# A change to a kernel

A Trainium2 kernel in raw Bass. Each change is traced through the code before it is run; then its result is given, and at the end why.

## The inputs

From the reference program:

~~~python
kernel_name = 'mk_xattn_ffn_d1_seqx_r4_dd53a2'
~~~

The reference program's inputs, by name, type and shape:

~~~text
x: float32 [16, 100, 256]
ctx_1024: float32 [16, 361, 256]
L0_xattn_q_w: float32 [256, 256]
L0_xattn_q_b: float32 [256]
L0_xattn_k_w: float32 [256, 256]
L0_xattn_k_b: float32 [256]
L0_xattn_v_w: float32 [256, 256]
L0_xattn_v_b: float32 [256]
L0_xattn_o_w: float32 [256, 256]
L0_xattn_o_b: float32 [256]
L0_ffn_router_w: float32 [8, 256]
L0_ffn_gate_w: float32 [8, 1024, 256]
L0_ffn_up_w: float32 [8, 1024, 256]
L0_ffn_down_w: float32 [8, 256, 1024]
~~~

## The kernel

This version passes the check below. Parts that the changes do not touch are left out, as marked.

~~~python
from contextlib import ExitStack
import numpy as np
import concourse.bass as bass
from concourse import mybir
F32 = mybir.dt.float32
F32R = mybir.dt.float32r
BF16 = mybir.dt.bfloat16
I32 = mybir.dt.int32
U32 = mybir.dt.uint32
ALU = mybir.AluOpType
ACT = mybir.ActivationFunctionType
AX = mybir.AxisListType
B, S, D = 16, 100, 256
H, DH, WINDOW = 16, 16, 64
E, FF, TOPK = 8, 1024, 2
EPS = 1e-5
TOK = B * S
P = 128
DC = D // P
HC = H // DC
FC = FF // P
NPAIR = B // 2
PT = 2 * S
QH = 4
NQ = 2 * H // QH
GRP = 4
ROWS = 112
TILE = GRP * ROWS
MAXT = -(-TOK // TILE)
REGION = (MAXT + 1) * TILE
RW = D + 1
# ... lines 32 to 34 left out
WC = WT // 2
# ... lines 36 to 39 left out
C_ID, C_TRI, C_ONE, C_MASK = 0, 128, 256, 384
# ... lines 41 to 46 left out
C_ALL = C_LT + (E + 1) * E
def shape_constants():
# ... lines 49 to 61 left out
    for n, (t, scale) in enumerate(((cos, DH ** -0.5), (sin, DH ** -0.5), (cos, 1), (sin, 1))):
# ... lines 63 to 69 left out
    rows = (np.arange(B)[None, :] * S + p[:, None]).astype(np.int32)
    pads = np.zeros((TILE, RW), np.float32)
    pads[:, D:] = (TOK + np.arange(TILE, dtype=np.int32))[:, None].view(np.float32)
    col = np.arange(TILE)
    slot = np.broadcast_to(col % ROWS * GRP + col // ROWS + 1, (S, TILE)).astype(np.float32)
    return c, rows, pads, np.ascontiguousarray(slot)
def build(nc, x, ctxT, wT, bT, brow, rwT, ffw, consts, rownum, padrows, slotno, out):
    ctx = ExitStack()
    with ctx:
# ... lines 79 to 82 left out
        def sem(name):
            return ctx.enter_context(nc.semaphore(name))
# ... lines 85 to 88 left out
        cst = sb("cst", [P, C_ALL])
        rows_sb = sb("rows_sb", [P, B], I32)
        ident = cst[:, C_ID:C_ID + P]
        ident_bf = sb("ident_bf", [P, P], BF16)
        tri_bf = sb("tri_bf", [P, P], BF16)
        ones_bf = sb("ones_bf", [P, P], BF16)
        mask_bf = sb("mask_bf", [P, QH, S], BF16)
        attb = sb("attb", [P, 2, DC])
        biasrow = sb("biasrow", [S, 2, D])
        rw_sb = sb("rw_sb", [P, DC, E])
        eps_exp = sb("eps_exp", [P, 2])
        x_all = sb("x_all", [S, B, D])
# ... lines 101 to 108 left out
        mv2 = sb("mv2", [S, 2, 2])
        ve2 = sb("ve2", [S, 2])
        rstd2 = sb("rstd2", [S, 2])
        xrow = sb("xrow", [S, 2, 2, RW])
        logits = sb("logits", [S, 2, E])
        top = sb("top", [S, NPAIR, 2, E])
        topi = sb("topi", [S, 2, E], U32)
        choice = sb("choice", [S, TOPK, 2])
        sel = sb("sel", [S, NPAIR, TOPK * 2, E])
        delta = sb("delta", [S, 2, TOPK, 2])
        etop = sb("etop", [S, 2, TOPK, 2])
        esum = sb("esum", [S, 2])
        erec = sb("erec", [S, 2])
        wtop = sb("wtop", [S, TOPK, 2])
        wsel = sb("wsel", [S, TOPK * 2, E])
        whalf = sb("whalf", [S, 2, E])
        chosen = sb("chosen", [S, 2, E], BF16)
        before = sb("before", [S, 3, E], BF16)
        place = sb("place", [S, 2, E])
        placed = sb("placed", [S, TOPK * 2, E])
        dest = sb("dest", [S, TOPK * 2])
        desti = sb("desti", [S, 2, TOPK * 2], U32)
        wacc = sb("wacc", [S, E])
        credit = sb("credit", [1, 4])
        table = sb("table", [1, 1])
        cnt = sb("cnt", [P, E])
        cnt1 = sb("cnt1", [P, E])
        crec = sb("crec", [P, E])
        meanw = sb("meanw", [P, E])
# ... lines 138 to 148 left out
        slot_sb = att_sb("slot_sb", [S, TILE])
        here = att_sb("here", [S, 2])
        onehot = att_sb("onehot", [S, 2, TILE], F32R)
        xr_hi = att_sb("xr_hi", [S, 2, 2, D], F32R)
        xr_lo = att_sb("xr_lo", [S, 2, 2, D], F32R)
        minus_one = att_sb("minus_one", [S, 2])
        attw = att_sb("attw", [P, 4, DC, D])
        ctx_all = att_sb("ctx_all", [P, DC, TOK])
        xn = att_sb("xn", [S, 2, D])
# ... lines 158 to 163 left out
        v_sb = att_sb("v_sb", [S, 2, 2, D])
# ... lines 165 to 177 left out
        x_hi = sb("x_hi", [P, DC, TILE], F32R)
        x_lo = sb("x_lo", [P, DC, TILE], F32R)
        act = sb("act", [P, 2, TILE])
        h_sb = sb("h_sb", [P, 2, TILE])
        h_hi = sb("h_hi", [P, FC, TILE], F32R)
        h_lo = sb("h_lo", [P, FC, TILE], F32R)
        y_sb = sb("y_sb", [ROWS, GRP, D])
        b_small = bank("b_small")
        b_proj = bank("b_proj")
        b_o = bank("b_o")
        b_s = [bank(f"b_s{n}") for n in range(3)]
        b_pt = bank("b_pt")
        b_pv = bank("b_pv")
        b_gate = [b_s[0], b_s[1]]
        b_up = [b_s[2], b_pt]
        b_xt = [b_proj, b_pv]
        b_y = [b_o, b_small]
# ... lines 195 to 200 left out
        def wpart(w):
            return (w[:, 0:WT].rearrange("p (c f) -> p c f", c=DC),
                    w[:, WT:2 * WT].rearrange("p (c f) -> p c f", c=DC),
                    w[:, 2 * WT:3 * WT].rearrange("p (f d) -> p f d", d=D))
# ... lines 205 to 231 left out
        s_pTc = sem("s_pTc")
# ... lines 233 to 239 left out
        s_x2 = sem("s_x2")
        s_out = sem("s_out")
        s_pad = sem("s_pad")
        s_var2 = sem("s_var2")
        s_rstd2 = sem("s_rstd2")
        s_xr = sem("s_xr")
# ... lines 246 to 249 left out
        s_dl = sem("s_dl")
        s_et = sem("s_et")
        s_ch = sem("s_ch")
        s_rk = sem("s_rk")
        s_rkc = sem("s_rkc")
        s_dest = sem("s_dest")
# ... lines 256 to 261 stand in the diff
        s_hot = sem("s_hot")
        s_placed6 = sem("s_placed6")
        s_wpair = sem("s_wpair")
        s_cnt = sem("s_cnt")
        s_wsum = sem("s_wsum")
        s_mean = sem("s_mean")
# ... lines 268 to 275 left out
        s_xhi = sem("s_xhi")
# ... lines 277 to 293 left out
        def _(sp):
            def load_rows(n, lo, hi):
                sp.dma_start(ctx_all[:, :, lo * PT:hi * PT], ctxT[:, :, lo * PT:hi * PT]).then_inc(s_ctx[n], 16)
                sp.dma_start(x_all[:, 2 * lo:2 * hi, :], x[2 * lo:2 * hi].rearrange("b s d -> s b d")
                             ).then_inc(s_x[n], 16)
            load_rows(0, 0, 1)
            sp.dma_start(cst[:, :], consts).then_inc(s_cst, 16)
            load_rows(1, 1, 2)
            sp.dma_start(out[TOK:TOK + TILE, :], padrows[:, 0:D]).then_inc(s_pad, 16)
            def key_blocks(i):
                sp.wait_ge(s_krot, i + 1)
                if i >= 2:
                    sp.wait_ge(s_s, NQ * (i - 1))
# ... lines 307 to 312 left out
            def store_x2(i):
                sp.wait_ge(s_x2, i + 1)
                sp.dma_start(out[tokens(i), :].rearrange("(b s) d -> s b d", b=2),
                             x_all[:, 2 * i:2 * i + 2, :]).then_inc(s_out, 16)
# ... lines 317 to 319 left out
            for i in pairs:
                if i + 1 < NPAIR:
                    key_blocks(i + 1)
                if i == 1:
                    sp.dma_start(slots[0:TILE, :], padrows).then_inc(s_pre, 16)
                    sp.dma_start(slot_sb[:, :], slotno).then_inc(s_slot, 16)
                if i >= 1:
                    store_x2(i - 1)
            for q in s_scat:
                sp.wait_ge(q, 16 * TOPK * 2 * (NPAIR // 2 - 1))
            sp.dma_start(xin[:, :, :].rearrange("p g w -> p (g w)"),
                         slots[0:TILE, :].rearrange("(p g) w -> p (g w)", g=GRP)).then_inc(s_early, 16)
            store_x2(NPAIR - 1)
            def write_tail(e):
                n = sp.value_load(counti[0:1, e:e + 1], min_val=0, max_val=TOK)
                row = nc.s_assert_within(n + e * REGION, 0, E * REGION - TILE)
                sp.dma_start(slots[bass.ds(row, TILE), :].rearrange("(p g) w -> p (g w)", g=GRP),
# ... lines 337 to 341 left out
            for e in range(E):
                lo = sp.value_load(first[0:1, e:e + 1], min_val=0, max_val=MAXTILES)
                hi = sp.value_load(first[0:1, e + 1:e + 2], min_val=0, max_val=MAXTILES)
                if e == 0:
                    for q in s_scat:
                        sp.wait_ge(q, 16 * TOPK * 2 * (NPAIR // 2))
                    sp.wait_ge(s_xt[DC - 1], 2)
                sp.wait_ge(s_tails[e % 2], 16 * (e // 2 + 1))
                with sp.Fori(lo, hi) as t:
                    sp.wait_ge(s_xt[DC - 1], t + 1)
                    sp.wait_ge(s_id, t + 1)
                    row = nc.s_assert_within(e * REGION + (t - lo) * TILE, 0, E * REGION - TILE)
                    sp.dma_start(xin[:, :, :].rearrange("p g w -> p (g w)"),
                                 slots[bass.ds(row, TILE), :].rearrange("(p g) w -> p (g w)", g=GRP)
# ... lines 356 to 362 left out
            sp.dma_start(xin[:, :, :].rearrange("p g w -> p (g w)"),
                         slots[0:TILE, :].rearrange("(p g) w -> p (g w)", g=GRP)).then_inc(s_in, 16)
# ... lines 365 to 369 left out
        def _(pe):
            def quad(n):
                return n // (H // QH), n % (H // QH)
            def scores(i, n):
                N = NQ * i + n
# ... lines 375 to 389 left out
            def probs_transpose(N):
                pe.wait_ge(s_p, N + 1)
                if N:
                    pe.wait_ge(s_pTc, N)
                for h in range(QH):
                    m = pe.transpose(b_pt[0:S, h * S:(h + 1) * S], probs[:, N % 3, h, :], ident[0:S, 0:S])
                m.then_inc(s_pT, 1)
            def values(N):
                i, n = divmod(N, NQ)
                b, s = quad(n)
                c = s * QH // HC
                pe.wait_ge(s_pTc, N + 1)
# ... lines 402 to 412 left out
            def xn_transpose(i):
# ... lines 414 to 417 left out
                small_free()
                for b in range(2):
                    for c in range(DC):
                        m = pe.transpose(b_small[:, (2 * c + b) * S:(2 * c + b + 1) * S],
                                         xn[:, b, c * P:(c + 1) * P], ident[0:S, 0:S])
                m.then_inc(s_xnT, 1)
                small_use(s_xnTc, i + 1)
            last_small = []
            def small_free():
                if last_small:
                    pe.wait_ge(*last_small[0])
            def small_use(s, v):
                last_small[:] = [(s, v)]
            def project(i, w, rhs, done):
# ... lines 432 to 435 left out
                m.then_inc(done, 1)
# ... lines 437 to 449 left out
            def v_project(i):
                pe.wait_ge(s_qc, i + 1)
                for b in range(2):
                    for k in range(DC):
                        t = i * PT + b * S
                        m = pe.matmul(b_proj[0:S, b * D:(b + 1) * D], ctx_all[:, k, t:t + S], wv[:, k, :],
                                      start=(k == 0), stop=(k == DC - 1))
                m.then_inc(s_v, 1)
            def den_transpose(r):
                pe.wait_ge(s_rx, r + 1)
                small_free()
                for c in range(DC):
                    m = pe.transpose(b_small[:, c * S:(c + 1) * S],
                                     rdenx[:, c * HC:(c + 1) * HC, :].rearrange("p h d -> p (h d)"),
                                     ident[0:S, 0:S])
                m.then_inc(s_rT, 1)
                small_use(s_rTc, r + 1)
            def o_project(r):
                i, b = divmod(r, 2)
                pe.wait_ge(s_att, r + 1)
                if b == 0 and i:
                    pe.wait_ge(s_x2, i)
                for k in range(DC):
                    m = pe.matmul(b_o[0:S, b * D:(b + 1) * D], att[:, b, k, :], wo[:, k, :],
# ... lines 474 to 485 stand in the diff
                pe.wait_ge(s_x2Tc, i + 1)
                small_free()
                for b in range(2):
                    for c in range(DC):
                        m = pe.matmul(b_small[0:S, b * E:(b + 1) * E], xn2T[:, b, c, :], rw_sb[:, c, :],
                                      start=(c == 0), stop=(c == DC - 1))
                m.then_inc(s_lg, 1)
                small_use(s_lgc, i + 1)
            def ranks(i):
                pe.wait_ge(s_ch, i + 1)
                small_free()
# ... lines 497 to 502 stand in the diff
            def warm(count):
                for _ in range(count):
                    pe.matmul(b_s[0][0:S, 0:QH * S], ident_bf[0:S, 0:S], mask_bf[0:S].rearrange("p h s -> p (h s)"),
                              start=True, stop=True)
            def early_tile():
                pe.wait_ge(s_early, 16)
                for c in range(DC):
                    for g in range(GRP):
                        pe.matmul(b_xt[c][:, g * ROWS:(g + 1) * ROWS], xin[:, g, c * P:(c + 1) * P],
                                  ident[0:ROWS, 0:ROWS], is_transpose=True, start=(g == 0), stop=False,
                                  skip_group_check=True)
            def late_rows(i):
# ... lines 515 to 521 stand in the diff
                                          start=False, stop=(last and b == 1 and rows is xr_lo),
                                          skip_group_check=True)
                        if last and b == 1:
                            m.then_inc(s_xt[c], 1)
                if not last:
                    m.then_inc(s_placed6, 1)
            for i in range(-1, NPAIR + 2):
                cur, nxt, prv, old = 0 <= i < NPAIR, i + 1 < NPAIR, 0 <= i - 1 < NPAIR, 0 <= i - 2
                for n in range(NQ):
                    N = NQ * i + n
                    for m in ((N - 4,) if n % 4 == 0 else (N - 3,) if n % 4 == 2 else ()):
                        if 0 <= m < NQ * NPAIR:
# ... lines 534 to 552 left out
                    if 0 <= N - 2 < NQ * NPAIR:
# ... lines 554 to 566 left out
                    if n % 4 in (0, 1) and 0 <= N - 3 < NQ * NPAIR:
                        values(N - 3)
                    if n == 2 and i == NPAIR:
                        warm(2)
                    if n == 2 and 0 <= i - 2 < NPAIR:
                        route_logits(i - 2)
                    if n == 2 and i == NPAIR:
# ... lines 574 to 588 stand in the diff
                    for g in range(GRP):
                        m = pe.transpose(b_xt[c][:, g * ROWS:(g + 1) * ROWS], xin[:, g, c * P:(c + 1) * P],
                                         ident[0:ROWS, 0:ROWS])
                    m.then_inc(s_xt[c], 1)
            def hidden(par, t, f):
                cols = slice(f * P, (f + 1) * P)
                for which, banks, done in ((0, b_gate, s_gate), (1, b_up, s_up)):
                    wh, wl = wpart(w_hi[par])[which], wpart(w_lo[par])[which]
# ... lines 597 to 606 stand in the diff
                if f == 0:
                    pe.wait_ge(s_y, 2 * t + 2)
                wh, wl = wpart(w_hi[par])[2], wpart(w_lo[par])[2]
                for g in groups:
                    o = b_y[g // 2][0:ROWS, g % 2 * D:(g % 2 + 1) * D]
                    for k, (left, right) in enumerate(((h_hi, wh), (h_hi, wl), (h_lo, wh))):
                        m = pe.matmul(o, left[:, f, g * ROWS:(g + 1) * ROWS], right[:, f, :],
                                      start=(f == 0 and k == 0 and g % 2 == 0), stop=(f == FC - 1 and k == 2),
                                      skip_group_check=True)
                    if f == FC - 1 and g % 2:
                        m.then_inc(s_down, 1)
            def block(t, par, last):
                for f in range(FC):
                    if f >= 2:
                        pe.wait_ge(s_h, FC * t + f - 1)
                    if f == FC - 1 and not last:
# ... lines 623 to 626 left out
                for f in range(FC - 3, FC - 1):
                    project_down(par, t, f, range(3))
                project_down(par, t, FC - 1, range(2))
                for f in range(FC - 3, FC - 1):
                    project_down(par, t, f, (3,))
                project_down(par, t, FC - 1, range(2, GRP))
                if last:
# ... lines 634 to 642 left out
        def _(act_e):
# ... lines 644 to 651 left out
            def evac_proj(i, which, ready, done):
                a.wait_ge(ready, i + 1)
                if i >= 1:
                    a.wait_ge(s_krot if which else s_qrot, i)
                for c in range(DC):
                    m = nc.scalar.activation(proj[:, which, 2 * c:2 * c + 2, :],
                                             b_proj[:, c * PT:(c + 1) * PT].rearrange("p (b s) -> p b s", b=2),
                                             ACT.Identity, bias=attb[:, which, c:c + 1])
                m.then_inc(done, 1)
            def den_copy(r):
# ... lines 662 to 664 left out
                nc.scalar.copy(rdenT[:, :, :].rearrange("p c s -> p (c s)"),
                               b_small[:, 0:DC * S]).then_inc(s_rTc, 1)
            def xn_copy(i):
# ... lines 668 to 670 left out
                nc.scalar.copy(xnT[:, :, :].rearrange("p c t -> p (c t)"),
                               b_small[:, 0:DC * PT]).then_inc(s_xnTc, 1)
            def x2_copy(i):
                a.wait_ge(s_x2T, i + 1)
                if i >= 1:
                    a.wait_ge(s_lg, i)
                nc.scalar.copy(xn2T[:, :, :, :].rearrange("p b c s -> p (b c s)"),
                               b_small[:, 0:DC * PT]).then_inc(s_x2Tc, 1)
            def top_exponentials(i):
                a.wait_ge(s_dl, i + 1)
# ... lines 681 to 686 stand in the diff
            def weights_high(e, par, k):
                a.wait_ge(s_raw[k], 16 * (e + 2))
                cols = slice(k * WC, (k + 1) * WC)
                nc.scalar.copy(w_hi[1 - par][:, cols], w_raw[:, cols]).then_inc(s_whi, 1)
            a.wait_ge(s_wk, 32)
            for i in range(-1, NPAIR + 2):
                cur, nxt, prv = 0 <= i < NPAIR, i + 1 < NPAIR, 0 <= i - 1 < NPAIR
                for n in range(NQ):
                    N = NQ * i + n
# ... lines 696 to 699 left out
                    if 0 <= N - 2 < NQ * NPAIR:
                        M = N - 2
                        a.wait_ge(s_pT, M + 1)
                        if M >= 3:
                            a.wait_ge(s_pv, M - 2)
                        nc.scalar.copy(probsT[:, M % 3].rearrange("p h s -> p (h s)"),
                                       b_pt[0:S, 0:QH * S]).then_inc(s_pTc, 1)
                    if n == 5 and 0 <= i - 2 < NPAIR:
# ... lines 708 to 717 stand in the diff
                                        ffw[0][:, k * WC:(k + 1) * WC]).then_inc(s_raw[k], 16)
                    if cur:
                        a.wait_ge(s_max, N + 1)
                        if N >= 3:
                            a.wait_ge(s_pT, N - 2)
# ... lines 723 to 725 left out
                        for h in range(QH):
                            k = n % 4 * QH + h
                            m = nc.scalar.activation(probs[:, N % 3, h, :], b_s[N % 3][0:S, h * S:(h + 1) * S],
                                                     ACT.Exp, bias=negmax[:, N % 4, h:h + 1],
                                                     accum_out=psums[:, r % 2, k:k + 1])
                        m.then_inc(s_p, 1)
                    if n == 2 and 0 <= i - 2 < WCH:
                        weights_high(-1, 1, i - 2)
                    if n == 1 and nxt:
                        xn_copy(i + 1)
                    if n == (0 if i < 0 else 1) and nxt:
# ... lines 737 to 742 stand in the diff
                    nc.scalar.copy(x_hi[:, c, :], b_xt[c][:, 0:TILE]).then_inc(s_xhi, 1)
            def silu(t, f):
                a.wait_ge(s_gate, FC * t + f + 1)
                nc.scalar.activation(act[:, f % 2, :], b_gate[f % 2][:, 0:TILE], ACT.Silu).then_inc(s_act, 1)
            def hidden_high(t, f):
                a.wait_ge(s_h, FC * t + f + 1)
# ... lines 749 to 753 left out
            def take_output(t, e):
                a.wait_ge(s_idnow, t + 1)
                a.wait_ge(s_mean, 1)
                for n in range(GRP // 2):
                    a.wait_ge(s_down, 2 * t + n + 1)
                    nc.scalar.activation(y_sb[:, 2 * n:2 * n + 2, :].rearrange("p g d -> p (g d)"),
                                         b_y[n][0:ROWS, :], ACT.Copy, scale=meanw[0:ROWS, e:e + 1]
                                         ).then_inc(s_y, 1)
            def step(t, e, par, split, again):
                for f in range(FC):
                    silu(t, f)
                    hidden_high(t, f)
                    if split and f < WCH:
                        weights_high(e, par, f)
                    if split and again and 1 <= f <= WCH:
# ... lines 769 to 771 left out
                a.wait_ge(s_up, FC * (t + 1))
# ... lines 773 to 785 left out
            nc.scalar.activation(table[:, :], cst[0:1, C_ONE:C_ONE + 1], ACT.Silu)
# ... lines 787 to 793 left out
        def _(v):
            V = nc.vector
            links = [0]
            def link(ins):
                links[0] += 1
                ins.then_inc(dve, 1)
                v.wait_ge(dve, links[0])
            def bc(ap, shape):
                return ap.to_broadcast(shape)
            link(V.memset(before[:, :, :], 0.0))
            def norm_stats(src, st, m, done):
# ... lines 805 to 808 left out
                for b in range(2):
                    ins = V.bn_aggr(m[:, b, :], st[:, b, :])
                ins.then_inc(done, 1)
            def xn_stats(i):
                v.wait_ge(s_x[min(i, 2)], 16)
                norm_stats(x_all[:, 2 * i:2 * i + 2, :], stats, mv, s_var)
            def xn_write(i):
# ... lines 816 to 818 left out
                for b in range(2):
                    ins = V.tensor_scalar(xn[:, b, :], x_all[:, 2 * i + b, :], mv[:, b, 0:1], rstd[:, b:b + 1],
                                          ALU.subtract, ALU.mult)
                ins.then_inc(s_xn, 1)
            rope = cst[:, C_ROPE:C_ROPE + 4 * S].rearrange("p (t s) -> p t s", t=4)
            def rotate(i, which, ready, o, done):
                v.wait_ge(ready, i + 1)
                src, sw = proj[:, which], swap[:, which]
                link(V.stream_shuffle(sw, src, [p ^ (DH // 2) for p in range(32)]))
                V.tensor_tensor(src, src, bc(rope[:, 2 * which:2 * which + 1, :], [P, 2 * DC, S]), ALU.mult)
                link(V.tensor_tensor(sw, sw, bc(rope[:, 2 * which + 1:2 * which + 2, :], [P, 2 * DC, S]), ALU.mult))
                V.tensor_tensor(o, src, sw, ALU.add).then_inc(done, 1)
# ... lines 831 to 835 left out
            def q_rotate(i):
                if i >= 2:
                    v.wait_ge(s_s, NQ * (i - 1))
                rotate(i, 0, s_qc, qrot[:, i % 2], s_qrot)
            def v_write(i):
                v.wait_ge(s_v, i + 1)
                if i >= 2:
                    v.wait_ge(s_pv, NQ * (i - 1))
                V.tensor_tensor(v_sb[:, i % 2], b_proj[0:S, 0:2 * D].rearrange("p (b d) -> p b d", b=2),
                                bc(biasrow[:, 0:1, :], [S, 2, D]), ALU.add).then_inc(s_vc, 1)
            def den(r):
                v.wait_ge(s_p, 4 * r + 4)
                link(V.reciprocal(rden[:, r % 2, :], psums[:, r % 2, :]))
                if r:
                    v.wait_ge(s_rT, r)
                V.tensor_copy(rdenx[:, :, :], bc(rden[:, r % 2, :].unsqueeze(2), [S, H, DH])).then_inc(s_rx, 1)
            def attend(r):
# ... lines 853 to 856 left out
                V.scalar_tensor_tensor(out=ev0[:, :, :], in0=pv[:, :, 0, :], scalar=cst[:, C_PAR:C_PAR + 1],
                                       in1=rdenT[:, :, :], op0=ALU.mult, op1=ALU.mult)
                link(V.scalar_tensor_tensor(out=ev1[:, :, :], in0=pv[:, :, 1, :],
                                            scalar=cst[:, C_PAR + 1:C_PAR + 2],
                                            in1=rdenT[:, :, :], op0=ALU.mult, op1=ALU.mult))
                if r >= 2:
                    v.wait_ge(s_o, r - 1)
                V.tensor_tensor(att[:, b], ev0[:, :, :], ev1[:, :, :], ALU.add).then_inc(s_att, 1)
            def residual(i):
                v.wait_ge(s_o, 2 * i + 2)
                xs = x_all[:, 2 * i:2 * i + 2, :]
                v.wait_ge(s_xob, i + 1)
                ins = V.tensor_tensor(xs, b_o[0:S, 0:2 * D].rearrange("p (b d) -> p b d", b=2), xs, ALU.add)
# ... lines 870 to 875 stand in the diff
                    v.wait_ge(s_scat[i % 2], 16 * TOPK * 2 * (i // 2))
                for b in range(2):
                    V.tensor_copy(xrow[:, i % 2, b, D:RW].bitcast(I32), rows_sb[0:S, 2 * i + b:2 * i + b + 1])
                    ins = V.tensor_scalar(xrow[:, i % 2, b, 0:D], x_all[:, 2 * i + b, :], mv2[:, b, 0:1],
                                          rstd2[:, b:b + 1], ALU.subtract, ALU.mult)
                ins.then_inc(s_xr, 1)
            def choose(i):
                v.wait_ge(s_lg, i + 1)
                V.tensor_copy(logits[:, :, :].rearrange("p b e -> p (b e)"), b_small[0:S, 0:2 * E]).then_inc(s_lgc, 1)
                v.wait_ge(s_lgc, i + 1)
                for b in range(2):
                    V.max(top[:, i, b, :], logits[:, b, :]).then_inc(dve, 1)
                    links[0] += 1
                v.wait_ge(dve, links[0])
                for b in range(2):
                    V.max_index(topi[:, b, :], top[:, i, b, :], logits[:, b, :]).then_inc(dve, 1)
                    links[0] += 1
            def choose_masks(i):
# ... lines 894 to 903 stand in the diff
                link(V.tensor_tensor(before[:, 1, :], before[:, 0, :], chosen[:, 0, :], ALU.add))
                V.tensor_tensor(before[:, 2, :], before[:, 1, :], chosen[:, 1, :], ALU.add).then_inc(s_ch, 1)
            def places(i):
                v.wait_ge(s_rk, i + 1)
                V.tensor_tensor(place[:, :, :], b_small[0:S, 0:2 * E].rearrange("p (b e) -> p b e", b=2),
                                bc(cst[0:S, C_BASE:C_BASE + E].unsqueeze(1), [S, 2, E]), ALU.add
                                ).then_inc(s_rkc, 1)
                v.wait_ge(s_rkc, i + 1)
            def destinations(i):
                m = sel[:, i]
                for k in range(TOPK):
                    ins = V.tensor_tensor(placed[:, 2 * k:2 * k + 2, :], m[:, 2 * k:2 * k + 2, :], place[:, :, :], ALU.mult)
                link(ins)
                link(V.tensor_reduce(dest[:, :], placed[:, :, :], AX.X, ALU.add))
# ... lines 918 to 942 stand in the diff
                V.tensor_tensor(w_lo[1 - par][:, cols], w_raw[:, cols], w_hi[1 - par][:, cols],
                                ALU.subtract).then_inc(s_wlo, 1)
            for n, free in enumerate((s_xt[DC - 1], s_id, s_y, s_y)):
                V.memset(credit[:, n:n + 1], 0.0).then_inc(free, 1)
            xn_stats(0)
            v.wait_ge(s_cst, 16)
            V.tensor_copy(ident_bf[:, :], cst[:, C_ID:C_ID + P]).then_inc(s_setup, 1)
            V.tensor_copy(tri_bf[:, :], cst[:, C_TRI:C_TRI + P]).then_inc(s_setup, 1)
            V.tensor_copy(ones_bf[:, :], cst[:, C_ONE:C_ONE + P]).then_inc(s_setup, 1)
            V.tensor_copy(mask_bf[:, :, :],
                          bc(cst[:, C_MASK:C_MASK + S].unsqueeze(1), [P, QH, S])).then_inc(s_setup, 1)
            for i in range(-1, NPAIR + 2):
                cur, nxt, prv, old = 0 <= i < NPAIR, i + 1 < NPAIR, 0 <= i - 1 < NPAIR, 0 <= i - 2
                for n in range(NQ):
                    N = NQ * i + n
# ... lines 958 to 964 left out
                                        b_s[N % 3][0:S, 0:QH * S].rearrange("p (h s) -> p h s", h=QH),
                                        AX.X, ALU.max, negate=True).then_inc(s_max, 1)
                    if n == 0 and nxt:
                        xn_write(i + 1)
                    if n == 1 and prv:
# ... lines 970 to 982 stand in the diff
                        k_rotate(i + 1)
                    if n == 2 and 0 <= i - 2 < NPAIR:
# ... lines 985 to 992 stand in the diff
                        residual(i - 1)
                    if n == 5 and cur:
                        den(2 * i)
                    if n == 5 and 0 <= i - 2 < NPAIR - 2:
                        places(i - 2)
# ... lines 998 to 1003 left out
                        rows_write(i - 1)
                    if n == 7 and nxt:
                        if i < 0:
                            v.wait_ge(s_w, 16 * 5)
# ... lines 1008 to 1017 stand in the diff
            link(V.tensor_tensor(upto[:, :, :], bc(ntile[:, :].unsqueeze(1), [1, E + 1, E]),
                                 cst[0:1, C_LT:C_ALL].rearrange("p (j e) -> p j e", e=E), ALU.mult))
            link(V.tensor_reduce(first_f[:, :], upto[:, :, :], AX.X, ALU.add))
            V.scalar_tensor_tensor(out=plan[:, :], in0=first_f[:, 1:E + 1], scalar=float(1 << FIELD),
                                   in1=first_f[:, 0:E], op0=ALU.mult, op1=ALU.add)
            V.tensor_copy(first[:, :], first_f[:, :]).then_inc(s_first, 1)
            V.tensor_copy(counti[:, :], cnt[0:1, :]).then_inc(s_tail, 1)
            def x_low(t):
                for c in range(DC):
                    v.wait_ge(s_xhi, DC * t + c + 1)
                    V.tensor_tensor(x_lo[:, c, :], b_xt[c][:, 0:TILE], x_hi[:, c, :], ALU.subtract).then_inc(s_xlo, 1)
            def take_ids(t):
                v.wait_ge(s_in, 16 * (t + 1))
                V.tensor_copy(idnext[:, :], xin[:, :, D:RW].rearrange("p g w -> p (g w)").bitcast(I32)
                              ).then_inc(s_id, 1)
            def gated(t, f):
                v.wait_ge(s_up, FC * t + f + 1)
                v.wait_ge(s_act, FC * t + f + 1)
                V.tensor_tensor(h_sb[:, f % 2, :], b_up[f % 2][:, 0:TILE], act[:, f % 2, :], ALU.mult).then_inc(s_h, 1)
            def hidden_low(t, f):
                v.wait_ge(s_hhi, FC * t + f + 1)
                V.tensor_tensor(h_lo[:, f, :], h_sb[:, f % 2, :], h_hi[:, f, :], ALU.subtract).then_inc(s_hlo, 1)
            def step(t, e, par, split):
                for f in range(FC):
                    gated(t, f)
# ... lines 1043 to 1049 stand in the diff
                        take_ids(t + 1)
                x_low(t + 1)
            def expert(e, par):
                lo, hi, end = tiles_of(v, e)
                step(lo, e, par, True)
                with v.If(end - lo), v.Fori(lo + 1, hi) as t:
                    step(t, e, par, False)
            def last_expert(e, par):
                lo, hi, _ = tiles_of(v, e)
# ... lines 1059 to 1064 stand in the diff
            v.wait_ge(s_wsum, 1)
            V.tensor_tensor(meanw[:, :], b_o[:, 0:E], crec[:, :], ALU.mult).then_inc(s_mean, 1)
            for e in range(E - 1):
                expert(e, e % 2)
            last_expert(E - 1, 1)
        @block.gpsimd
        def _(g):
            G = nc.gpsimd
            G.memset(eps_exp[:, :], -0.5).then_inc(s_zero, 1)
            G.memset(minus_one[:, :], -1.0).then_inc(s_zero, 1)
            G.memset(kblk[:, :, :, :, :].rearrange("p a c h t -> p (a c h t)"), 0.0).then_inc(s_zero, 1)
            ps = [0]
            def inverse_deviation(i, var, m, v_e, o, done, used):
# ... lines 1078 to 1080 left out
                G.tensor_scalar(v_e[:, :], m[:, :, 1], EPS, None, ALU.add).then_inc(pool_self, 1)
                ps[0] += 1
                g.wait_ge(pool_self, ps[0])
                G.tensor_tensor(o[:, :], v_e[:, :], eps_exp[0:S, :], ALU.pow).then_inc(done, 1)
            def pool_link(ins):
                ins.then_inc(pool_self, 1)
                ps[0] += 1
                g.wait_ge(pool_self, ps[0])
            def weight_sums(i):
                g.wait_ge(s_et, i + 1)
                et = etop[:, i % 2]
                pool_link(G.tensor_tensor(esum[:, :], et[:, 0, :], et[:, 1, :], ALU.add))
# ... lines 1093 to 1101 stand in the diff
                    G.tensor_tensor(wacc[:, :], wacc[:, :], whalf[:, 1, :], ALU.add).then_inc(s_wpair, 1)
# ... lines 1103 to 1108 stand in the diff
                    g.wait_ge(s_pre, 16)
                if i == NPAIR - 2:
                    g.wait_ge(s_early, 16)
                for c in columns:
                    G.indirect_dma_start(slots, bass.IndirectOffsetOnAxis(desti[:, i % 2, c:c + 1], 0),
                                         xrow[:, i % 2, c % 2, :], None).then_inc(s_scat[i % 2], 16)
            g.wait_ge(s_zero, 3)
            for i in range(-1, NPAIR + 2):
                if i + 1 < NPAIR:
# ... lines 1118 to 1122 left out
                    xs = x_all[:, 2 * i + 2:2 * i + 4, :]
                    G.tensor_tensor(xs, xs, biasrow[:, 1:2, :].to_broadcast([S, 2, D]), ALU.add).then_inc(s_xob, 1)
                if 0 <= i - 1 < NPAIR:
                    inverse_deviation(i - 1, s_var2, mv2, ve2, rstd2, s_rstd2, s_xr)
                if 0 <= i - 2 < NPAIR - 2:
                    scatter(i - 2)
                if i + 2 < NPAIR:
# ... lines 1130 to 1138 stand in the diff
            g.wait_ge(s_out, 16 * NPAIR)
            g.wait_ge(s_mean, 1)
            total = g.value_load(first[0:1, E:E + 1], min_val=1, max_val=MAXTILES)
            with g.Fori(0, total) as t:
                taken, added = g.to_reg(t + 2), g.to_reg(16 * GRP * (t + 1))
# ... lines 1144 to 1146 left out
                G.tensor_copy(idnow[:, :], idnext[:, :]).then_inc(s_idnow, 1)
                g.wait_ge(s_first, 1)
                g.wait_ge(s_idnow, copied)
                for n in range(GRP):
# ... lines 1151 to 1153 left out
                    G.indirect_dma_start(out, bass.IndirectOffsetOnAxis(idnow[:, n:n + 1], 0), y_sb[:, n, :], None,
                                         bounds_check=TOK + TILE - 1, oob_is_err=True,
                                         compute_op=ALU.add).then_inc(s_add, 16)
                g.wait_ge(s_first, 1)
                g.wait_ge(s_add, added)
def kernel(**inputs):
# ... lines 1160 to 1171 left out
    brow = np.ascontiguousarray(np.broadcast_to(np.stack([arr(f"L0_xattn_{n}_b") for n in "vo"]), (S, 2, D)))
# ... lines 1173 to 1181 left out
    out = nc.dram_tensor("out_0", (TOK + TILE, D), F32, kind="ExternalOutput").ap()
    build(nc, *args, out)
    r = _run(nc, [{f"in_{k}": a for k, a in host.items()}], core_ids=[0])
    return r.results[0]["out_0"][:TOK].reshape(B, S, D)
~~~

## The check

Each version is built for the chip and then run in the instruction-level simulator with its race detector on. The run must end, and the outputs must be finite and agree with the reference within bounds. A version can fail by a data race, a semaphore race, a deadlock, NaN or inf, wrong values, a read of memory that it has not written, or a refusal by the build. The simulator fills memory that was never written with NaN and refuses most reads of bytes that still belong to an earlier tile.

## Change 1, to the kernel above

~~~diff
--- before.py
+++ after.py
@@ -256,6 +256,10 @@
         s_scat = [sem(f"s_scat{i}") for i in range(2)]
         s_pre = sem("s_pre")
         s_slot = sem("s_slot")
+        s_xc = sem("s_xc")
+        s_here = sem("s_here")
+        s_abs = sem("s_abs")
+        s_hotA = sem("s_hotA")
         s_early = sem("s_early")
         s_xrh = sem("s_xrh")
         s_xrl = sem("s_xrl")
@@ -474,12 +478,16 @@
                                   start=(k == 0), stop=(k == DC - 1))
                 m.then_inc(s_o, 1)
             def x2_transpose(i):
-                pe.wait_ge(s_xr, i + 1)
+                if i == NPAIR - 1:
+                    pe.wait_ge(s_xc, 1)
+                else:
+                    pe.wait_ge(s_xr, i + 1)
                 small_free()
                 for b in range(2):
+                    rows = xn[:, b] if i == NPAIR - 1 else xrow[:, i % 2, b]
                     for c in range(DC):
                         m = pe.transpose(b_small[:, (2 * b + c) * S:(2 * b + c + 1) * S],
-                                         xrow[:, i % 2, b, c * P:(c + 1) * P], ident[0:S, 0:S])
+                                         rows[:, c * P:(c + 1) * P], ident[0:S, 0:S])
                 m.then_inc(s_x2T, 1)
                 small_use(s_x2Tc, i + 1)
             def route_logits(i):
@@ -497,6 +505,13 @@
                 o = b_small[0:S, 0:2 * E]
                 pe.matmul(o, tri_bf[0:S, 0:S], chosen[:, :, :].rearrange("p b e -> p (b e)"),
                           start=True, stop=False)
+                if i == NPAIR - 1:
+                    pe.matmul(o[:, E:2 * E], ones_bf[0:S, 0:S], chosen[:, 0, :],
+                              start=False, stop=False)
+                    pe.matmul(o, ones_bf[0:S, 0:S], before[:, 0:1, :].to_broadcast([S, 2, E]),
+                              start=False, stop=True).then_inc(s_rk, 1)
+                    small_use(s_rkc, i + 1)
+                    return
                 pe.matmul(o, ones_bf[0:S, 0:S], before[:, 0:2, :].rearrange("p b e -> p (b e)"),
                           start=False, stop=True).then_inc(s_rk, 1)
                 small_use(s_rkc, i + 1)
@@ -515,7 +530,10 @@
                 last = i == NPAIR - 1
                 pe.wait_ge(s_xrl, i - NPAIR + 3)
                 for b in range(2):
-                    pe.wait_ge(s_hot, 2 * (i - NPAIR + 2) + b + 1)
+                    if last and b == 0:
+                        pe.wait_ge(s_hot, 1)
+                    else:
+                        pe.wait_ge(s_hotA, 3 if last else b + 1)
                     for c in range(DC):
                         for rows in (xr_hi, xr_lo):
                             m = pe.matmul(b_xt[c][:, 0:TILE], rows[:, i % 2, b, c * P:(c + 1) * P], onehot[:, b, :],
@@ -574,15 +592,18 @@
                         warm(1)
                     if n == 2 and i == NPAIR + 1:
                         late_rows(NPAIR - 2)
-            pe.wait_ge(s_ch, NPAIR)
-            small_free()
-            pe.matmul(b_small[:, 0:E], ones_bf[0:S, :], before[:, 2, :],
-                      start=True, stop=True).then_inc(s_cnt, 1)
+            pe.wait_ge(s_pTc, NQ * NPAIR)
+            for k, counts in enumerate((before[:, 0, :], chosen[:, 0, :], chosen[:, 1, :])):
+                m = pe.matmul(b_pt[:, 0:E], ones_bf[0:S, :], counts, start=(k == 0), stop=(k == 2))
+            m.then_inc(s_cnt, 1)
             warm(4)
             late_rows(NPAIR - 1)
             pe.wait_ge(s_wpair, NPAIR)
-            pe.matmul(b_o[:, 0:E], cst[0:S, C_ONE:C_ONE + P], wacc[:, :],
-                      start=True, stop=True).then_inc(s_wsum, 1)
+            for k in range(TOPK * 2 + 1):
+                part = wsel[:, k - 1, :] if k else wacc[:, :]
+                m = pe.matmul(b_o[:, 0:E], cst[0:S, C_ONE:C_ONE + P], part,
+                              start=(k == 0), stop=(k == TOPK * 2))
+            m.then_inc(s_wsum, 1)
             def tile_transpose(t):
                 pe.wait_ge(s_in, 16 * (t + 1))
                 for c in range(DC):
@@ -597,10 +618,12 @@
                     o = banks[f % 2][:, 0:TILE]
                     for c in range(DC):
                         if f == 0 and which == 0:
+                            pe.wait_ge(s_xhi, DC * t + c + 1)
+                        pe.matmul(o, wl[:, c, cols], x_hi[:, c, :], start=(c == 0), stop=False)
+                        pe.matmul(o, wh[:, c, cols], x_hi[:, c, :], start=False, stop=False)
+                        if f == 0 and which == 0:
                             pe.wait_ge(s_xlo, DC * t + c + 1)
-                        pe.matmul(o, wh[:, c, cols], x_hi[:, c, :], start=(c == 0), stop=False)
-                        pe.matmul(o, wh[:, c, cols], x_lo[:, c, :], start=False, stop=False)
-                        m = pe.matmul(o, wl[:, c, cols], x_hi[:, c, :], start=False, stop=(c == DC - 1))
+                        m = pe.matmul(o, wh[:, c, cols], x_lo[:, c, :], start=False, stop=(c == DC - 1))
                     m.then_inc(done, 1)
             def project_down(par, t, f, groups=range(GRP)):
                 pe.wait_ge(s_hlo, FC * t + f + 1)
@@ -681,6 +704,19 @@
                 if i >= 2:
                     a.wait_ge(s_wpair, i - 1)
                 nc.scalar.activation(etop[:, i % 2], delta[:, i % 2], ACT.Exp).then_inc(s_et, 1)
+            def near_columns(i, b):
+                last = i == NPAIR - 1
+                a.wait_ge(s_here, 2 if last else 1)
+                if last:
+                    a.wait_ge(s_placed6, 1)
+                else:
+                    a.wait_ge(s_slot, 16)
+                done = 3 if last else b + 1
+                nc.scalar.activation(onehot[:, b, :], slot_sb[:, :], ACT.Abs, bias=here[:, b:b + 1], scale=-1.0
+                                     ).then_inc(s_abs, 1)
+                a.wait_ge(s_abs, done)
+                nc.scalar.activation(onehot[:, b, :], onehot[:, b, :], ACT.Relu, bias=1.0, scale=-1.0
+                                     ).then_inc(s_hotA, 1)
             def rows_high(i):
                 a.wait_ge(s_xr, i + 1)
                 nc.scalar.copy(xr_hi[:, i % 2], xrow[:, i % 2, :, 0:D]).then_inc(s_xrh, 1)
@@ -708,10 +744,12 @@
                         top_exponentials(i - 2)
                     if n == 1 and i == NPAIR:
                         rows_high(NPAIR - 2)
+                    if n == 0 and 0 <= i - 2 < NPAIR:
+                        x2_copy(i - 2)
                     if n == 0 and i == NPAIR + 1:
                         rows_high(NPAIR - 1)
-                    if n == 0 and 0 <= i - 2 < NPAIR:
-                        x2_copy(i - 2)
+                        for b in range(2):
+                            near_columns(NPAIR - 2, b)
                     if n == 1 and i == 1:
                         for k in range(WCH):
                             a.dma_start(w_raw[:, k * WC:(k + 1) * WC],
@@ -737,6 +775,7 @@
                         evac_proj(i + 1, 1, s_k, s_kc)
                     if n == 2 and nxt:
                         evac_proj(i + 1, 0, s_q, s_qc)
+            near_columns(NPAIR - 1, 1)
             def x_high(t):
                 for c in range(DC):
                     a.wait_ge(s_xt[c], t + 1 + c)
@@ -870,6 +909,11 @@
                 ins.then_inc(s_x2, 1)
                 v.wait_ge(s_x2, i + 1)
                 norm_stats(xs, stats2, mv2, s_var2)
+            def rows_center(i):
+                v.wait_ge(s_var2, i + 1)
+                for b in range(2):
+                    ins = V.tensor_scalar(xn[:, b, :], x_all[:, 2 * i + b, :], mv2[:, b, 0:1], None, ALU.subtract)
+                ins.then_inc(s_xc, 1)
             def rows_write(i):
                 v.wait_ge(s_rstd2, i + 1)
                 if i >= 2:
@@ -894,10 +938,14 @@
                 v.wait_ge(dve, links[0])
                 link(V.tensor_copy(choice[:, :, :].rearrange("p k b -> p b k"), topi[:, :, 0:TOPK]))
                 m = sel[:, i]
-                V.tensor_copy(before[:, 0, :], before[:, 2, :])
+                if i < NPAIR - 1:
+                    V.tensor_copy(before[:, 0, :], before[:, 2, :])
                 link(V.tensor_tensor(m, bc(cst[0:S, C_EXP:C_EXP + E].unsqueeze(1), [S, 4, E]),
                                      bc(choice[:, :, :].rearrange("p k b -> p (k b)").unsqueeze(2), [S, 4, E]),
                                      ALU.is_equal))
+            def last_counts():
+                m = sel[:, NPAIR - 1]
+                V.tensor_tensor(chosen[:, :, :], m[:, 0:2, :], m[:, 2:4, :], ALU.add).then_inc(s_ch, 1)
             def choose_counts(i):
                 m = sel[:, i]
                 link(V.tensor_tensor(chosen[:, :, :], m[:, 0:2, :], m[:, 2:4, :], ALU.add))
@@ -918,25 +966,31 @@
                 if i >= 2:
                     v.wait_ge(s_scat[i % 2], 16 * TOPK * 2 * (i // 2))
                 V.tensor_copy(desti[:, i % 2, :], dest[:, :]).then_inc(s_dest, 1)
-            def rows_low(i):
-                v.wait_ge(s_xrh, i - NPAIR + 3)
-                V.tensor_tensor(xr_lo[:, i % 2], xrow[:, i % 2, :, 0:D], xr_hi[:, i % 2], ALU.subtract
-                                ).then_inc(s_xrl, 1)
-            def hot_columns(i):
-                link(V.scalar_tensor_tensor(out=here[:, :], in0=place[:, :, 0], scalar=1.0, in1=chosen[:, :, 0],
-                                            op0=ALU.add, op1=ALU.mult))
-                if i == NPAIR - 2:
-                    v.wait_ge(s_slot, 16)
-                else:
-                    v.wait_ge(s_placed6, 1)
-                for b in range(2):
-                    V.tensor_tensor(onehot[:, b, :], slot_sb[:, :], bc(here[:, b:b + 1], [S, TILE]), ALU.is_equal
-                                    ).then_inc(s_hot, 1)
+            def here_columns(i):
+                v.wait_ge(s_rk, i + 1)
+                if i == NPAIR - 1:
+                    v.wait_ge(s_ch, NPAIR)
+                    v.wait_ge(s_hotA, 2)
+                V.scalar_tensor_tensor(out=here[:, :],
+                                       in0=b_small[0:S, 0:2 * E].rearrange("p (b e) -> p b e", b=2)[:, :, 0],
+                                       scalar=1.0, in1=chosen[:, :, 0], op0=ALU.add, op1=ALU.mult
+                                       ).then_inc(s_here, 1)
+            def hot_column():
+                v.wait_ge(s_here, 2)
+                v.wait_ge(s_placed6, 1)
+                V.tensor_tensor(onehot[:, 0, :], slot_sb[:, :], bc(here[:, 0:1], [S, TILE]), ALU.is_equal
+                                ).then_inc(s_hot, 1)
             def top_differences(i):
                 if i >= 2:
                     v.wait_ge(s_et, i - 1)
-                V.tensor_tensor(delta[:, i % 2].rearrange("p k b -> p b k"), top[:, i, :, 0:TOPK],
-                                bc(top[:, i, :, 0:1], [S, 2, TOPK]), ALU.subtract).then_inc(s_dl, 1)
+                if i < NPAIR - 1:
+                    V.tensor_tensor(delta[:, i % 2].rearrange("p k b -> p b k"), top[:, i, :, 0:TOPK],
+                                    bc(top[:, i, :, 0:1], [S, 2, TOPK]), ALU.subtract).then_inc(s_dl, 1)
+                    return
+                for b in range(2):
+                    ins = V.tensor_scalar(delta[:, i % 2, :, b], top[:, i, b, 0:TOPK], top[:, i, b, 0:1],
+                                          rstd2[:, b:b + 1], ALU.subtract, ALU.mult)
+                ins.then_inc(s_dl, 1)
             def weights_low(e, par, k):
                 v.wait_ge(s_whi, WCH * (e + 1) + k + 1)
                 cols = slice(k * WC, (k + 1) * WC)
@@ -970,13 +1024,11 @@
                         den(2 * i - 1)
                     if n == 1 and 0 <= i - 3 < WCH:
                         weights_low(-1, 1, i - 3)
-                    if n == 1 and i == NPAIR:
-                        rows_low(NPAIR - 2)
                     if n == 0 and i == NPAIR + 1:
+                        here_columns(NPAIR - 2)
                         places(NPAIR - 2)
-                        hot_columns(NPAIR - 2)
                         destinations(NPAIR - 2)
-                        rows_low(NPAIR - 1)
+                        V.tensor_copy(before[:, 0, :], before[:, 2, :])
                     if n == 2 and prv:
                         attend(2 * i - 1)
                     if n == (0 if i < 0 else 2) and nxt:
@@ -985,8 +1037,11 @@
                         choose(i - 2)
                     if n == 3 and i == NPAIR:
                         residual(i - 1)
-                    if n == 3 and 0 <= i - 2 < NPAIR:
+                        rows_center(i - 1)
+                    if n == 3 and 0 <= i - 2 < NPAIR - 1:
                         choose_counts(i - 2)
+                    if n == 3 and i == NPAIR + 1:
+                        last_counts()
                     if n == 3 and 0 <= i - 2 < NPAIR:
                         top_differences(i - 2)
                     if n == 4 and prv and i < NPAIR:
@@ -1008,10 +1063,10 @@
                         v_write(i + 1)
                     if n == 7 and i + 2 < NPAIR:
                         xn_stats(i + 2)
-            places(NPAIR - 1)
-            hot_columns(NPAIR - 1)
+            here_columns(NPAIR - 1)
+            hot_column()
             v.wait_ge(s_cnt, 1)
-            link(V.tensor_copy(cnt[:, :], b_small[:, 0:E]))
+            link(V.tensor_copy(cnt[:, :], b_pt[:, 0:E]))
             link(V.tensor_tensor(over[:, :, :], bc(cnt[0:1, :].unsqueeze(2), [1, E, MAXT]),
                                  cst[0:1, C_THR:C_LT].rearrange("p (e j) -> p e j", e=E), ALU.is_gt))
             link(V.tensor_reduce(ntile[:, :], over[:, :, :], AX.X, ALU.add))
@@ -1043,7 +1098,7 @@
                     hidden_low(t, f)
                     if split and f < WCH:
                         weights_low(e, par, f)
-                    if e == 0 and split and f == FC - 5:
+                    if e == 0 and split and f == FC - 3:
                         take_ids(0)
                     if f == FC - 2:
                         v.wait_ge(s_idnow, t + 1)
@@ -1059,6 +1114,7 @@
                 with v.Fori(lo, hi) as t:
                     step(t, e, par, False)
             x_low(0)
+            places(NPAIR - 1)
             destinations(NPAIR - 1)
             link(V.tensor_scalar(cnt1[:, :], cnt[:, :], 1.0, None, ALU.max))
             link(V.reciprocal(crec[:, :], cnt1[:, :]))
@@ -1093,9 +1149,13 @@
                 pool_link(G.tensor_tensor(erec[:, :], esum[:, :], minus_one[:, :], ALU.pow))
                 pool_link(G.tensor_tensor(wtop[:, :, :], et, erec[:, :].unsqueeze(1).to_broadcast([S, TOPK, 2]),
                                           ALU.mult))
-                pool_link(G.tensor_tensor(wsel[:, :, :], sel[:, i],
+                ins = (G.tensor_tensor(wsel[:, :, :], sel[:, i],
                                           wtop[:, :, :].rearrange("p k b -> p (k b)").unsqueeze(2)
                                           .to_broadcast([S, TOPK * 2, E]), ALU.mult))
+                if i == NPAIR - 1:
+                    ins.then_inc(s_wpair, 1)
+                    return
+                pool_link(ins)
                 pool_link(G.tensor_tensor(whalf[:, :, :], wsel[:, 0:2, :], wsel[:, 2:4, :], ALU.add))
                 if i:
                     pool_link(G.tensor_tensor(wacc[:, :], wacc[:, :], whalf[:, 0, :], ALU.add))
@@ -1103,6 +1163,10 @@
                 else:
                     G.tensor_tensor(wacc[:, :], whalf[:, 0, :], whalf[:, 1, :], ALU.add).then_inc(s_wpair, 1)
                 g.wait_ge(s_wpair, i + 1)
+            def rows_low(i):
+                g.wait_ge(s_xrh, i - NPAIR + 3)
+                G.tensor_tensor(xr_lo[:, i % 2], xrow[:, i % 2, :, 0:D], xr_hi[:, i % 2], ALU.subtract
+                                ).then_inc(s_xrl, 1)
             def scatter(i, columns=range(TOPK * 2)):
                 g.wait_ge(s_dest, i + 1)
                 if i == 0:
@@ -1130,9 +1194,11 @@
                     inverse_deviation(i + 2, s_var, mv, ve, rstd, s_rstd, s_xn)
                 if 0 <= i - 2 < NPAIR:
                     weight_sums(i - 2)
+                if i == NPAIR - 1:
+                    rows_low(NPAIR - 2)
                 if i == NPAIR:
-                    scatter(i - 2, range(TOPK))
-            scatter(NPAIR - 2, range(TOPK, TOPK * 2))
+                    rows_low(NPAIR - 1)
+            scatter(NPAIR - 2)
             scatter(NPAIR - 1)
             g.wait_ge(s_first, 1)
             g.wait_ge(s_pad, 16)
~~~

### Trace

1. The hunks, in order.
- Four semaphores are added: s_xc, s_here, s_abs, s_hotA.
- x2_transpose takes `xn[:, b]` for pair 7 (NPAIR = 8, NQ = 8) and waits on s_xc.
- ranks(7) uses three matmuls into b_small, one with a broadcast `before[:, 0:1]`.
- late_rows waits on s_hotA or s_hot.
- The token count goes to b_pt from three matmuls; the weight sum in b_o takes five.
- hidden runs `wl*x_hi` and `wh*x_hi` before the s_xlo wait.
- ScalarE gains near_columns and swaps x2_copy with rows_high.
- VectorE gains rows_center, last_counts, here_columns and hot_column. top_differences scales by rstd2, places(7) moves after x_low(0), and take_ids(0) moves from f=3 to f=5.
- GpSimd takes rows_low, a short last weight_sums, and an unsplit scatter(6).

2. rows_center writes xn for pair 7. Could xn still be in use? Its last reader is xn_transpose(7) on TensorE. VectorE runs residual(7) first, which waits `s_o, 2 * i + 2` = 16, posted by a much later TensorE matmul. The write is ordered. s_xc is attached to the second write, and x2_transpose(7) waits for 1. mv2 is covered by `v.wait_ge(s_var2, i + 1)`.

3. Are unscaled logits harmless? The printed route_logits has only a matmul and no bias, so a row's logits differ from the old ones by the positive factor rstd. The order of max and max_index is kept. top_differences(7) then computes (top - top0) * rstd2 per batch, two [S,1] F32 pointer scalars. VectorE waited `s_rstd2` 8 in rows_write(7) at i=8, before n=3 of i=9. s_dl still rises by one, to 8.

4. Queue order near the end, pair 6. VectorE at i=9, n=0: here_columns(6) waits s_rk 7, reads b_small and chosen, then posts s_here 1. places(6) posts s_rkc 7, freeing b_small for x2_transpose(7). VectorE does not wait for ScalarE in this stretch. ScalarE at i=9, n=0: x2_copy(7) comes first, then rows_high(7), then near_columns(6). So s_x2Tc 8 does not sit behind the s_here wait, and route_logits(7) and choose(7) can proceed.

5. GpSimd at i=7: inverse_deviation(6), scatter(5), weight_sums(5), then rows_low(6) waiting s_xrh 1. That comes from ScalarE at i=8, n=1, and needs s_xr 7, which VectorE writes after the s_rstd2 7 that GpSimd has already posted. rows_write(7) needs s_scat[1] 192, supplied by scatters 1, 3, 5, all issued. At i=8, inverse_deviation(7) precedes weight_sums(6) and rows_low(7). rows_low(7) waits s_xrh 2, from ScalarE at i=9, n=0. No cycle appears.

6. The carried count: `before[:, 0]` is copied from `before[:, 2]` at i=9, n=0. TensorE's ranks(6) read slot 0, and VectorE has waited s_rk 7. That same s_rk follows s_ch 7, so slot 2 is written. choose_masks(7) skips the copy. last_counts writes chosen later on the same queue and posts s_ch 8; chosen's readers ranks(6) and here_columns(6) are finished.

7. ranks(7) by value: batch 0 gets tri*chosen0 + ones*before0; batch 1 gets tri*chosen1 + ones*chosen0 + ones*before0. The old `before[:, 1]` was before0 + chosen0, so the sums match. The first matmul opens all 16 columns with start; the middle one adds to 8 of them, whose bits are set. The moving operand is [S,2,8] with a zero step against a [S,16] output: 16 columns both. This relies on the builder comparing sizes rather than dimension lists, which no printed line settles.

8. here_columns drops place for raw b_small, omitting column 0 of C_BASE. Is that column zero? Its table is left out. `n + e * REGION` in write_tail puts expert 0 at row 0, which agrees with zero but does not establish how tri counts. No fault can be drawn from this. in0 alone is in PSUM, which is legal on VectorE.

9. near_columns: Abs(here - slot), then Relu(1 - that), gives 1 at equality and 0 for integer distances of at least 1. Unchosen rows have here = 0 while slots start at 1. s_abs reaches 1, 2, 3, and each Relu waits for its own value. For pair 7, VectorE waits s_hotA 2 before rewriting here, and both onehot writers wait s_placed6 1. hot_column no longer waits s_slot; s_placed6 implies late_rows(6), which waited s_hotA, which ScalarE posts after `s_slot, 16`. late_rows(7) waits s_hot 1 and s_hotA 3, both supplied. `bias=1.0` is an immediate, and the Trainium skill's ScalarE page allows immediate scale and bias.

10. b_pt holds the count. Old reads end with `s_pTc, NQ * NPAIR`. The next writer is hidden(0, f=1), as b_up[1]. It follows the f=0 s_xlo wait, and x_low(0) follows the linked `cnt` copy on VectorE. b_small stays unread by places(7) until after x_low(0); its next writer is project_down through b_y[1], which waits s_hlo 1, posted after places(7). The bank is free by then.

11. The weight sum: k=0 takes wacc, k=1..4 the four rows of wsel. wacc for pair 6 is complete through `g.wait_ge(s_wpair, i + 1)`, and the last wsel posts s_wpair 8. b_o was read by residual(7) long before, and meanw reads it ahead of any project_down.

12. hidden: could `wl` be read before VectorE writes w_lo, now that s_xlo comes later? x_high(t+1) follows hidden_high(t,7) on ScalarE, which waits s_h for gated(t,7). VectorE issues gated(t,7) after weights_low up to k=6. WCH is at most 7, since setup runs i-3 to 6 for the first set. So s_xhi implies w_lo. For t=0, TensorE already passed s_hot, posted after all setup weights_low. b_gate[0] was last read by silu(t,6), earlier than x_high on the same queue; ScalarE is strict FIFO in the Trainium skill's TensorE page. b_up is written only after both s_xlo waits.

13. take_ids(0) at f=5 precedes the s_idnow wait at f=6, and its s_in load depends on scatter(7), whose s_dest 8 is posted before the first step. ScalarE's take_output waits s_idnow after its f loop, so this closes too.

14. Memory reuse: xn, onehot, here and xr_lo come from att_sb, whose overlay is left out. Their last readers all finish before s_xt 2 of late_rows(7) or earlier on TensorE, ahead of expert work.

15. Nothing printed fails. The riskiest new access is the early `wl` read before s_xlo; `a.wait_ge(s_h, FC * t + f + 1)` ahead of x_high closes it. Residual doubt lies in the base column and the broadcast operand. The forecast is a pass.

Verdict before the run: it passes the check (chance of passing: 74 in 100).

### Result

The version passed the check.

## Why change 1 passed

A near version failed with a data race:

~~~text
PsumBankConflict: PSUM bank conflict (core 0): PE WRITE(b_o) and the earlier DVE READ(b_o) both use PSUM bank 2, partitions 0-31, and nothing orders them: the earlier instruction is DVE instruction #487 and engine PE is only synchronized with DVE instructions through #486.
Prior Instruction I-7571 : DVE TensorCopy wait:S[s_cnt]>=1 out=[dt.float32@cnt_set:[[8, 128], [1, 8]]] in=[dt.float32@b_o_set:[[512, 128], [1, 8]]]  update:S[dve]++1
[cut]
~~~

From that version to this one:

~~~diff
--- before.py
+++ after.py
@@ -593,7 +593,7 @@
                     if n == 2 and i == NPAIR + 1:
                         late_rows(NPAIR - 2)
-            pe.wait_ge(s_x2, NPAIR)
+            pe.wait_ge(s_pTc, NQ * NPAIR)
             for k, counts in enumerate((before[:, 0, :], chosen[:, 0, :], chosen[:, 1, :])):
-                m = pe.matmul(b_o[:, 0:E], ones_bf[0:S, :], counts, start=(k == 0), stop=(k == 2))
+                m = pe.matmul(b_pt[:, 0:E], ones_bf[0:S, :], counts, start=(k == 0), stop=(k == 2))
             m.then_inc(s_cnt, 1)
             warm(4)
@@ -602,5 +602,5 @@
             for k in range(TOPK * 2 + 1):
                 part = wsel[:, k - 1, :] if k else wacc[:, :]
-                m = pe.matmul(b_o[:, E:2 * E], cst[0:S, C_ONE:C_ONE + P], part,
+                m = pe.matmul(b_o[:, 0:E], cst[0:S, C_ONE:C_ONE + P], part,
                               start=(k == 0), stop=(k == TOPK * 2))
             m.then_inc(s_wsum, 1)
@@ -1067,5 +1067,5 @@
             hot_column()
             v.wait_ge(s_cnt, 1)
-            link(V.tensor_copy(cnt[:, :], b_o[:, 0:E]))
+            link(V.tensor_copy(cnt[:, :], b_pt[:, 0:E]))
             link(V.tensor_tensor(over[:, :, :], bc(cnt[0:1, :].unsqueeze(2), [1, E, MAXT]),
                                  cst[0:1, C_THR:C_LT].rearrange("p (e j) -> p e j", e=E), ALU.is_gt))
@@ -1120,5 +1120,5 @@
             link(V.reciprocal(crec[:, :], cnt1[:, :]))
             v.wait_ge(s_wsum, 1)
-            V.tensor_tensor(meanw[:, :], b_o[:, E:2 * E], crec[:, :], ALU.mult).then_inc(s_mean, 1)
+            V.tensor_tensor(meanw[:, :], b_o[:, 0:E], crec[:, :], ALU.mult).then_inc(s_mean, 1)
             for e in range(E - 1):
                 expert(e, e % 2)
~~~

The easiest break is a PSUM bank that VectorE still reads while TensorE opens a new sum in it. In the near version the count went to `b_o[:, 0:E]` and the weight sum to `b_o[:, E:2 * E]`. The columns are disjoint but the bank is the same. Between `late_rows(NPAIR - 1)` and the weight sum, TensorE waits only for `pe.wait_ge(s_wpair, NPAIR)`, a GpSimd signal. Its last VectorE signal is likely `s_hot` from `hot_column()`, matching #486. The `cnt` copy is the next VectorE instruction, #487, and nothing tells TensorE it has finished. The message names exactly that read and a TensorE write of `b_o`, bank 2.

Here the count sits in `b_pt` and is read by `V.tensor_copy(cnt[:, :], b_pt[:, 0:E])`. ScalarE's old reads of `b_pt` end with `pe.wait_ge(s_pTc, NQ * NPAIR)`, a count of 64. TensorE next writes the bank as `b_up[1]`, in `hidden` at f=1, after the f=0 wait on `s_xlo`. VectorE posts that in `x_low(0)`, after the linked copy. Of the two sums, `b_o` now holds only the weight sum, read after `s_wsum`; `project_down` waits for `s_hlo`, posted after the `meanw` read.

The message supplies the deciding rule. The Trainium skill's PSUM page agrees: guard by bank and quadrant, not by address. The chip was not run.

The trace in hindsight. The forecast was right. Step 10 decided it: it names the old readers, the `cnt` copy and the next writer of `b_pt`, and the lines between them. Step 11 names the readers and the next writer of `b_o`, but not the waits between them. Step 15 nevertheless ranks the early `wl` read as riskiest; the near version shows the bank reuse was the place that broke.



Step 8 left the base column open, step 14 rests on the omitted overlay, and step 13's placing of `take_output` after the f loop rests on omitted lines. The bound on WCH in step 12 is inferred, as its definition is not printed. The pass answers the builder doubt of step 7 and the base-column doubt of step 8 for this check only.

To carry over. When a small sum moves to another PSUM bank, list every other engine's last read of that bank and find the wait that puts it before TensorE's next write there; disjoint columns in the same bank and partitions do not remove the need.
